# A change to a kernel

A Trainium2 kernel in raw Bass. Each change is traced through the code before it is run; then its result is given, and at the end why.

## The inputs

From the reference program:

~~~python
kernel_name = 'mk_adaln_ffn_d1_seqx_r8_3888e0'
~~~

The reference program's inputs, by name, type and shape:

~~~text
x: float32 [8, 128, 256]
cond_2048: float32 [8, 256]
L0_cond_Wq: float32 [128, 128]
L0_cond_Wk: float32 [128, 128]
L0_cond_Wv: float32 [128, 128]
L0_cond_b: float32 [1]
L0_ffn_w_gate: float32 [1024, 256]
L0_ffn_w_up: float32 [1024, 256]
L0_ffn_w_down: float32 [256, 1024]
L0_ffn_ln_weight: float32 [1024]
~~~

## The kernel

This version passes the check below. Parts that the changes do not touch are left out, as marked.

~~~python
import concourse.bass as bass
from concourse import mybir
from contextlib import ExitStack
B, C, T = 8, 128, 256
NH, DH = 16, 8
I = 1024
P = 128
NHP = NH // 2
QT = T // P
SPLITS = ((0, 0), (0, 1), (0, 2), (1, 0), (1, 1), (2, 0))
SLOTS = 8
MAX_ROWS = slice(5 * SLOTS + 6, 11 * SLOTS, SLOTS)
BIAS_ROWS = slice(5 * SLOTS + 7, 11 * SLOTS, SLOTS)
LOADS = 2 * len(SPLITS) + 2
SCALE = 1.0 / DH ** 0.5
NEG = 1.0e30
EPS = 1e-5
RMS_EPS = 1e-6
QMAX = 127.0
MAGIC = 12582912.0
GROUPS = (0, 1, 3, 5, B)
HEAD_COLS = 2 * (DH + 1)
PAIR_COLS = 2 * HEAD_COLS
BF16_ONES = 1.0019378662109375
LAG = 1
FIRST, LAST = -1, B
QK_SLOTS = {(-1, 3): 3, (-1, 5): 4, (0, 3): 5, (0, 5): 6, (2, 1): 7}
V_SLOTS = {(-1, 1): 1, (-1, 2): 2, (-1, 4): 3, (0, 1): 4, (1, 3): 5, (2, 3): 6, (3, 3): 7}
VALUES_AT = ((4, 5), (6,), (7,), (), (0,), (1,), (2,), (3,))
T_BANKS = 3
INTS_SLOT = (5, 3)
WEIGHT_SUM_SLOTS = {(-1, 2): (0,), (-1, 4): (1,), (-1, 6): (2,), (-1, 7): (3,), (0, 0): (4, 5)}
WEIGHT_TOTAL_SLOT = (1, 1)
EARLY = (("qk", 1), ("v", 0), ("qk", 2))
AHEAD = 3
KNOWN = B - 2
NP_RING = 8
RING = 4
def has(b):
    return 0 <= b < B
def steps(n):
    return range(8 if n < B else 4)
def extra_units(n, k):
    names = []
    if (n, k) in QK_SLOTS:
# ... lines 46 to 61 left out
def unit_numbers():
    order = list(EARLY)
    for n in range(FIRST, LAST + 1):
        for k in steps(n):
            pair = 8 * n + k - LAG
            ongoing = 0 <= pair < 8 * B
            halves = [("t", 2 * pair), ("t", 2 * pair + 1)] if ongoing else []
            if has(n + 1):
                order += halves[:1] + extra_units(n, k) + halves[1:]
# ... lines 71 to 74 left out
def adaln_ffn_kernel(nc, x, cond, wqkT, wvT, att_b, wgT, wuT, wdT, ln_w, out):
    f32 = mybir.dt.float32
    bf16 = mybir.dt.bfloat16
    ALU = mybir.AluOpType
    ACT = mybir.ActivationFunctionType
    AX = mybir.AxisListType
    bias_scr = nc.dram_tensor("bias_scr", (B, 2, 3, T), bf16).ap()
    ctx = ExitStack()
    with ctx:
        def sb(name, shape, dt):
            return ctx.enter_context(nc.sbuf_tensor(name, shape, dt))
        def pb(name, shape, dt):
            return ctx.enter_context(nc.psum_tensor(name, shape, dt))
        def sem(name):
            return ctx.enter_context(nc.semaphore(name))
# ... lines 90 to 100 left out
        ident_f = sb("ident_f", [P, P], f32)
# ... lines 102 to 128 left out
        w_inv = sb("w_inv", [P, 3], f32)
        ln_bc = sb("ln_bc", [P, I], f32)
        g_scale = sb("g_scale", [P, B], f32)
        g_half = sb("g_half", [P, B], f32)
        u_scale = sb("u_scale", [P, B], f32)
        u_sq = sb("u_sq", [P, B], f32)
        silu_g = sb("silu_g", [P, 2, 512], f32)
        hid = sb("hid", [P, 2, 2, 512], f32)
        hid_sq = sb("hid_sq", [P, I], f32)
        h_ssq = sb("h_ssq", [P, B], f32)
        hw = sb("hw", [P, 3, I], f32)
        h_amax = sb("h_amax", [P, B], f32)
        h_ms = sb("h_ms", [P, B], f32)
        half_neg = sb("half_neg", [P, 1], f32)
        h_rs = sb("h_rs", [P, B], f32)
        h_step = sb("h_step", [P, B], f32)
        u_down = sb("u_down", [P, B], f32)
        u_tmp = sb("u_tmp", [P, B], f32)
        u_eps = sb("u_eps", [P, B], f32)
        h_lim = sb("h_lim", [P, B], f32)
        h_qs = sb("h_qs", [P, B], f32)
        h_os = sb("h_os", [P, B], f32)
        h_m = sb("h_m", [P, 2, I], f32)
        h_T = sb("h_T", [P, 2, 8, P], bf16)
        o_sb = sb("o_sb", [P, 2, T], f32)
        s_ps = pb("s_ps", [P, 2, 2, 2, T], f32)
        t_ps = pb("t_ps", [P, T_BANKS, 2, T], f32)
        y_ps = pb("y_ps", [P, 512], f32)
        wqk_in = sem("wqk_in")
        wv_in = sem("wv_in")
        x_in = [sem(f"x_in{r}") for r in range(4)]
        mask_bc_in = [sem(f"mask_bc_in{r}") for r in range(4)]
        w_in = [sem(f"w_in{q}") for q in range(6)]
        ln_in = sem("ln_in")
        mask_in = sem("mask_in")
        bias_stored = sem("bias_stored")
# ... lines 165 to 183 left out
        unit_ready = sem("unit_ready")
        unit_free = [sem(f"unit_free{r}") for r in range(T_BANKS)]
        qk0_ready = sem("qk0_ready")
        q0_copied = sem("q0_copied")
# ... lines 188 to 190 left out
        pv_done = sem("pv_done")
        y_raw_ready = sem("y_raw_ready")
        yn_step = sem("yn_step")
        yq_scale = sem("yq_scale")
        scales_ready = sem("scales_ready")
        gu_ready = sem("gu_ready")
        silu_done = sem("silu_done")
        hid_done = sem("hid_done")
        sq_done = sem("sq_done")
        hw_done = sem("hw_done")
        amax_done = sem("amax_done")
        u_tmp_done = sem("u_tmp_done")
        step_done = sem("step_done")
        os_done = sem("os_done")
        hms_done = sem("hms_done")
        hs_pool = sem("hs_pool")
        gated = sem("gated")
        last_ints_ready = sem("last_ints_ready")
        last_ints_copied = sem("last_ints_copied")
        hm_done = sem("hm_done")
        hT_ready = sem("hT_ready")
        hT_copied = sem("hT_copied")
        down_ready = sem("down_ready")
        o_ready = sem("o_ready")
        unit = unit_numbers()
        def t_bank(u):
            return t_ps[:, u % T_BANKS].rearrange("p e t -> p (e t)")
        down_ps = [y_ps, t_bank(2)]
        def freed(name):
            return unit_free[unit[name] % T_BANKS]
        def wait_taken(engine, name):
            engine.wait_ge(freed(name), unit[name] // T_BANKS + 1)
        def load_part(queue, b, side, part):
            stack = (q_st, k_st)[side][b % RING]
            for slot in range(len(SPLITS)):
                if SPLITS[slot][side] == part:
                    queue.dma_start(stack[slot::SLOTS], parts[:, b % 2, side, part, :]).then_inc(stack_in[b % RING], 16)
        def load_mask(queue, r):
            b0, b1 = GROUPS[r], GROUPS[r + 1]
            queue.dma_start(mask_bc[:, b0:b1, :].rearrange("p b t -> p (b t)"),
                         cond[b0:b1].rearrange("b t -> (b t)").partition_broadcast(P)).then_inc(mask_bc_in[r], 16)
        def load_weights(queue, q):
            m, half = divmod(q, 2)
            n_a = (1, 1, 4)[m]
            src = (wgT, wuT, wdT)[m].rearrange("(h a p) n -> h p a n", p=P, a=n_a)[half]
            queue.dma_start(w_f[:, m, 1024 * half:1024 * half + 1024].rearrange("p (a n) -> p a n", a=n_a), src)\
              .then_inc(w_in[q], 16)
        def slot_number(n, k):
            return 8 * (n - (B - 1)) + k
        block = ctx.enter_context(nc.Block())
        @block.sync
        def _(sp):
            def load_x(r):
                b0, b1 = GROUPS[r], GROUPS[r + 1]
                sp.dma_start(x_sb[:, b0:b1, :], x[b0:b1].rearrange("b c t -> c b t")).then_inc(x_in[r], 16)
            def load_rows(b):
                if b < RING:
                    sp.wait_ge(q_zeroed, b + 1)
                    sp.wait_ge(k_zeroed, b + 1)
                    sp.wait_ge(small_const, 2)
                    sp.dma_start(q_st[b % RING][BIAS_ROWS], ones6[:, :, :].to_broadcast([6, NHP, T]))\
                      .then_inc(stack_in[b % RING], 16)
                else:
                    sp.wait_ge(unit_ready, unit["t", 16 * (b - RING + 1) - 1] + 1)
                    sp.dma_start(q_st[b % RING][MAX_ROWS], zeros6[:, :, :].to_broadcast([6, NHP, T]))\
                      .then_inc(stack_in[b % RING], 16)
            def load_bias(b):
                if b == 0:
                    sp.wait_ge(bias_stored, 16)
                sp.dma_start(k_st[b % RING][BIAS_ROWS],
                             bias_scr[b].rearrange("i k t -> (i k) t").unsqueeze(1).to_broadcast([6, NHP, T]))\
                  .then_inc(stack_in[b % RING], 16)
            def load_high(b, side):
                sp.wait_ge(hi_ready, b + 1)
                load_part(sp, b, side, 0)
            def load_low(b, sides):
                for part in (1, 2):
                    sp.wait_ge(parts_step, 3 * b + 1 + part)
                    for side in sides:
                        load_part(sp, b, side, part)
            def load_max_rows(b, tau):
                g = 2 * b + tau
                wait_taken(sp, ("rows", g))
                sp.dma_start(q_st[b % RING][MAX_ROWS, 4 * tau:4 * tau + 4, :], nm_rows[:, g % 2, :])\
                  .then_inc(nm_in[g % 2], 16)
# ... lines 276 to 288 left out
            for n in range(FIRST, LAST + 1):
# ... lines 290 to 295 left out
                if n == 3:
                    sp.dma_start(ln_bc[:, :], ln_w.partition_broadcast(P)).then_inc(ln_in, 16)
                if has(n + 2):
                    load_high(n + 2, 1)
# ... lines 300 to 314 left out
        def _(pool):
# ... lines 316 to 318 left out
            pool.memset(ident_b[:, :], 0.0).then_inc(ident_ready, 1)
            pool.memset(ident_f[:, :], 0.0).then_inc(ident_ready, 1)
            pool.wait_ge(mask_in, 32)
            pool.tensor_scalar(bias_t[:, 0, :], mask8[:, :], -1.0, NEG / SCALE, ALU.add, ALU.mult).then_inc(bias_step, 1)
            pool.tensor_scalar(bias_t[:, 1, :], mask8[:, :], b8[:, 0:1], 1.0 / SCALE, ALU.mult, ALU.mult)\
                .then_inc(bias_step, 1)
            pool.wait_ge(bias_step, 2)
            pool.tensor_tensor(bias_t[:, 0, :], bias_t[:, 0, :], bias_t[:, 1, :], ALU.add).then_inc(bias_step, 1)
            pool.wait_ge(bias_step, 3)
            pool.tensor_scalar(bias_parts[:, 0, 0, :], bias_t[:, 0, :], 1.0, 1.0, ALU.mult, ALU.mult).then_inc(bias_step, 1)
# ... lines 329 to 341 left out
            def negate_maxes(b, tau):
# ... lines 343 to 347 left out
                if g:
                    pool.wait_ge(unit_ready, unit["rows", g - 1] + 1)
                pool.tensor_scalar(part[0], m, -1.0, 1.0, ALU.mult, ALU.mult).then_inc(nm_step, 1)
                pool.wait_ge(nm_step, 5 * g + 1)
                pool.tensor_tensor(r[0], m, part[0], ALU.add).then_inc(nm_step, 1)
                pool.wait_ge(nm_step, 5 * g + 2)
                pool.tensor_scalar(part[1], r[0], -1.0, 1.0, ALU.mult, ALU.mult).then_inc(nm_step, 1)
                pool.wait_ge(nm_step, 5 * g + 3)
                pool.tensor_tensor(r[1], r[0], part[1], ALU.add).then_inc(nm_step, 1)
                pool.wait_ge(nm_step, 5 * g + 4)
                pool.tensor_scalar(part[2], r[1], -1.0, 1.0, ALU.mult, ALU.mult).then_inc(nm_step, 1)
# ... lines 359 to 376 left out
            def quantize_weights(step):
                m, k = divmod(step, 3)
                if k == 0:
                    pool.wait_ge(wscale_step, 3)
                    pool.wait_ge(abs_done, 6)
                    pool.tensor_scalar(w_f[:, m, :], w_f[:, m, :], w_inv[:, m:m + 1], MAGIC, ALU.mult, ALU.add)\
                        .then_inc(w_rounded, 1)
                elif k == 1:
                    pool.wait_ge(w_rounded, m + 1)
                    pool.tensor_scalar(w_f[:, m, :], w_f[:, m, :], MAGIC + 1.0, MAGIC - 1.0, ALU.min, ALU.max)\
                        .then_inc(w_clipped, 1)
                else:
                    pool.wait_ge(w_clipped, m + 1)
                    pool.tensor_scalar(w_q[:, m, :], w_f[:, m, :], 1.0, -MAGIC, ALU.mult, ALU.add)\
                        .then_inc(w_ready, 1)
            weight_steps = {2: ((), (0,)), 3: ((), (1,)), 4: ((), (2,)), 5: ((3, 4), (5,)), 6: ((6, 7), (8,))}
            split_parts(1)
            for n in range(FIRST, LAST + 1):
                if has(n):
                    negate_maxes(n, 1)
                if has(n + 3):
                    split_parts(n + 3)
                for step in weight_steps.get(n, ((), ()))[0]:
                    quantize_weights(step)
                if has(n + 1):
                    negate_maxes(n + 1, 0)
                for step in weight_steps.get(n, ((), ()))[1]:
                    quantize_weights(step)
            pool.wait_ge(ln_in, 16)
            def weight_hidden(u):
                b, f = divmod(u, 2)
                pool.wait_ge(hid_done, u + 1)
                if b >= 3:
                    pool.wait_ge(hm_done, 2 * b - 4)
                pool.tensor_tensor(hw[:, b % 3, 512 * f:512 * f + 512], hid[:, b % 2, f, :],
                                   ln_bc[:, 512 * f:512 * f + 512], ALU.mult).then_inc(hw_done, 1)
            def hidden_rms(b):
                c = slice(b, b + 1)
                pool.wait_ge(hms_done, b + 1)
                pool.tensor_tensor(h_rs[:, c], h_ms[:, c], half_neg[:, :], ALU.pow).then_inc(hs_pool, 1)
                pool.wait_ge(hs_pool, 2 * b + 1)
                pool.tensor_scalar(h_lim[:, c], h_ms[:, c], h_rs[:, c], u_eps[:, c], ALU.mult, ALU.mult)\
                    .then_inc(hs_pool, 1)
            for b in range(B + 1):
                if b < B:
                    weight_hidden(2 * b)
                if b >= 1:
                    hidden_rms(b - 1)
                if b < B:
                    weight_hidden(2 * b + 1)
        @block.scalar
        def _(act):
            def take(name):
                act.wait_ge(unit_ready, unit[name] + 1)
                return t_bank(unit[name])
            def exponentials(t):
                src = take(("t", t))
                if t >= NP_RING:
                    act.wait_ge(pv_done, (t - NP_RING) // 2 + 1)
                act.activation(probs[:, t % NP_RING].rearrange("p e t -> p (e t)"), src, ACT.Exp, scale=SCALE)\
                   .then_inc(freed(("t", t)), 1)
            def copy_qk(b):
                src = take(("qk", b))
                if b >= 4:
                    act.wait_ge(parts_step, 3 * (b - 4) + 1)
                act.activation(qk_f[:, b % 4].rearrange("p a t -> p (a t)"), src, ACT.Copy)\
                   .then_inc(freed(("qk", b)), 1)
            def place_values(b):
                src = take(("v", b))
                vv = src[:, 0:QT * C].rearrange("p (a s d) -> p a s d", s=2, d=DH)
                dst = v_pad[:, b].rearrange("p k a (s n) -> p (k a) s n", s=2)
                act.activation(dst[:, :, :, 0:DH], vv, ACT.Copy).then_inc(freed(("v", b)), 1)
            def copy_max_rows(g):
                src = take(("rows", g))
                if g >= 2:
                    act.wait_ge(nm_in[g % 2], 16 * (g // 2))
                act.activation(nm_rows[:, g % 2, :], src.bitcast(bf16)[0:24, 0:QT * P], ACT.Copy)\
                   .then_inc(freed(("rows", g)), 1)
            def quantize_y(b):
                act.wait_ge(yq_scale, 3 * b + 3)
                if b:
                    act.wait_ge(unit_ready, unit["ints", b - 1] + 1)
                src = take(("ych", b))
                act.activation(y_m[:, :], src[:, 0:T], ACT.Copy, bias=MAGIC, scale=y_qs[:, b:b + 1])\
                    .then_inc(freed(("ych", b)), 1)
            def copy_y_ints(b):
                src = take(("ints", b))
                act.activation(ffn_x[:, :, b, :], src[:, 0:T].rearrange("p (a c) -> p a c", a=QT), ACT.Copy, bias=-MAGIC)\
                    .then_inc(freed(("ints", b)), 1)
            def copy_y(b):
                act.wait_ge(pv_done, 8 * (b + 1))
                if b:
                    act.wait_ge(unit_ready, unit["ypos", b - 1] + 1)
                act.activation(y_raw[:, :, :].rearrange("p a t -> p (a t)"), y_ps[:, :], ACT.Copy)\
                    .then_inc(y_raw_ready, 1)
            def sum_weights(q):
                m, part = divmod(q, 2)
                act.wait_ge(w_in[q], 16)
                if q:
                    act.wait_ge(abs_done, q)
                act.activation(hid_sq[:, :], w_f[:, m, 1024 * part:1024 * part + 1024], ACT.Abs,
                               accum_out=w_abs[:, q:q + 1]).then_inc(abs_done, 1)
# ... lines 479 to 495 left out
            def tanh_unit(u):
                b, f = divmod(u, 2)
                if u == 0:
                    act.wait_ge(scales_ready, 6)
                act.wait_ge(gu_ready, u + 1)
                if u >= 2:
                    act.wait_ge(hid_done, u - 1)
                act.activation(silu_g[:, f, :], s_ps[:, f, 0].rearrange("p a t -> p (a t)"), ACT.Tanh,
                               scale=g_half[:, b:b + 1]).then_inc(silu_done, 1)
            def silu_unit(u):
                b, f = divmod(u, 2)
                if b == KNOWN:
                    act.wait_ge(scales_ready, 12)
                act.wait_ge(gu_ready, u + 1)
                act.wait_ge(hid_done, u - 1)
                act.activation(silu_g[:, f, :], s_ps[:, f, 0].rearrange("p a t -> p (a t)"), ACT.Silu,
                               scale=g_scale[:, b:b + 1]).then_inc(silu_done, 1)
            def square_hidden(b):
                act.wait_ge(hid_done, 2 * b + 2)
                if b:
                    act.wait_ge(sq_done, b)
                act.activation(hid_sq[:, :], hid[:, b % 2].rearrange("p f n -> p (f n)"), ACT.Square,
                               accum_out=h_ssq[:, b:b + 1]).then_inc(sq_done, 1)
            def hidden_mean(b):
                act.wait_ge(sq_done, b + 1)
                act.activation(h_ms[:, b:b + 1], h_ssq[:, b:b + 1], ACT.Copy, bias=RMS_EPS, scale=u_sq[:, b:b + 1])\
                    .then_inc(hms_done, 1)
            def copy_last_ints():
                act.wait_ge(last_ints_ready, 1)
                act.activation(ffn_x[:, :, B - 1, :], t_bank(2)[:, 0:T].rearrange("p (a c) -> p a c", a=QT), ACT.Copy,
                               bias=-MAGIC).then_inc(last_ints_copied, 1)
            def copy_hidden_t(b, f):
                act.wait_ge(hT_ready, 2 * b + f + 1)
                if b >= 2 and f == 0:
                    act.wait_ge(down_ready, b - 1)
                act.activation(h_T[:, b % 2, 4 * f:4 * f + 4].rearrange("p a t -> p (a t)"), t_bank(f), ACT.Copy,
                               bias=-MAGIC).then_inc(hT_copied, 1)
            for n in range(FIRST, LAST + 1):
                for k in steps(n):
# ... lines 535 to 538 left out
                    if k == 0 and has(n - 2):
                        quantize_y(n - 2)
                    if ongoing:
                        exponentials(2 * pair)
# ... lines 543 to 557 left out
                    if ongoing and has(n + 1):
                        exponentials(2 * pair + 1)
                    for q in WEIGHT_SUM_SLOTS.get((n, k), ()):
                        sum_weights(q)
                    s = slot_number(n, k)
                    if 0 < s and s % 2:
                        tanh_unit(s // 2)
                    if s in (5, 9):
                        square_hidden(s // 4 - 1)
                    if s in (7, 11):
                        hidden_mean(s // 4 - 1)
            for b in range(AHEAD, B + 3):
                if b < B:
                    silu_unit(2 * b)
                if has(b - 1):
                    square_hidden(b - 1)
                if b < B:
                    silu_unit(2 * b + 1)
                if has(b - 1):
                    hidden_mean(b - 1)
                if b == AHEAD:
                    quantize_y(B - 1)
                if b == AHEAD + 1:
                    copy_last_ints()
                if has(b - 3):
                    copy_hidden_t(b - 3, 0)
                    copy_hidden_t(b - 3, 1)
        @block.vector
        def _(dve):
            def clear_stacks(r):
                dve.memset(q_st[r][:, :, :].rearrange("p h t -> p (h t)").bitcast(f32), 0.0).then_inc(q_zeroed, 1)
                dve.memset(k_st[r][:, :, :].rearrange("p h t -> p (h t)").bitcast(f32), BF16_ONES).then_inc(k_zeroed, 1)
            clear_stacks(0)
            blocks = v_pad[:, :, :, :, :].rearrange("p b k a n -> p (b k a) n")
            dve.memset(blocks[:, :, DH + 1:HEAD_COLS], 0.0).then_inc(v_zeroed, 1)
            heads = v_pad[:, :, :, :, :].rearrange("p b k a (s n) -> p (b k a s) n", s=2)
# ... lines 594 to 609 left out
            def mean_weights():
                wait_taken(dve, ("total", 0))
                dve.tensor_reduce(w_sums[:, :], w_tot[:, :].rearrange("p (m q) -> p m q", q=2), AX.X, ALU.add)\
                   .then_inc(wscale_step, 1)
                dve.wait_ge(wscale_step, 1)
                dve.tensor_scalar(w_mean[:, :], w_sums[:, :], 1.0 / (I * T), EPS, ALU.mult, ALU.max)\
                   .then_inc(wscale_step, 1)
                dve.wait_ge(wscale_step, 2)
                dve.reciprocal(w_inv[:, :], w_mean[:, :]).then_inc(wscale_step, 1)
            def normalize_y(b):
                u = unit["ypos", b]
                y = t_bank(u).rearrange("p (a n) -> p a n", n=32)[:, :, 0:2 * (DH + 1)]
                y = y.rearrange("p a (s n) -> p a s n", s=2)
                dve.wait_ge(unit_ready, u + 1)
                dve.reciprocal(y_rec[:, :, :].unsqueeze(3), y[:, :, :, DH:DH + 1]).then_inc(yn_step, 1)
                dve.wait_ge(yn_step, b + 1)
                if b:
                    dve.wait_ge(unit_ready, unit["ych", b - 1] + 1)
                dve.tensor_tensor(y_n[:, :, :].rearrange("p q (a s d) -> p (q a) s d", s=2, d=DH), y[:, :, :, 0:DH],
                                  y_rec[:, :, :].unsqueeze(3).to_broadcast([P, 16, 2, DH]), ALU.mult)\
                   .then_inc(freed(("ypos", b)), 1)
            def scale_y(b):
                u = unit["ych", b]
                dve.wait_ge(unit_ready, u + 1)
                dve.tensor_reduce(y_amax[:, b:b + 1], t_bank(u)[:, 0:T], AX.X, ALU.max,
                                  apply_absolute_value=True).then_inc(yq_scale, 1)
                dve.wait_ge(yq_scale, 3 * b + 1)
                dve.tensor_scalar(y_step[:, b:b + 1], y_amax[:, b:b + 1], EPS, 1.0 / QMAX, ALU.max, ALU.mult)\
                   .then_inc(yq_scale, 1)
                dve.wait_ge(yq_scale, 3 * b + 2)
                dve.reciprocal(y_qs[:, b:b + 1], y_step[:, b:b + 1]).then_inc(yq_scale, 1)
            def scale_tokens(g):
                c = slice(0, KNOWN) if g == 0 else slice(KNOWN, B)
                dve.tensor_scalar(g_scale[:, c], y_step[:, c], w_mean[:, 0:1], None, ALU.mult).then_inc(scales_ready, 1)
                dve.tensor_scalar(g_half[:, c], y_step[:, c], w_mean[:, 0:1], 0.5, ALU.mult, ALU.mult)\
                   .then_inc(scales_ready, 1)
                dve.tensor_scalar(u_scale[:, c], y_step[:, c], w_mean[:, 1:2], None, ALU.mult).then_inc(scales_ready, 1)
                dve.wait_ge(scales_ready, 6 * g + 3)
                dve.scalar_tensor_tensor(out=u_sq[:, c], in0=u_scale[:, c], scalar=1.0 / I, in1=u_scale[:, c],
                                         op0=ALU.mult, op1=ALU.mult).then_inc(scales_ready, 1)
                dve.tensor_scalar(u_down[:, c], u_scale[:, c], w_mean[:, 2:3], None, ALU.mult).then_inc(scales_ready, 1)
                dve.tensor_scalar(u_tmp[:, c], u_scale[:, c], 1.0 / EPS, None, ALU.mult).then_inc(u_tmp_done, 1)
                dve.wait_ge(u_tmp_done, g + 1)
                dve.reciprocal(u_eps[:, c], u_tmp[:, c]).then_inc(scales_ready, 1)
            def tanh_gate_times_up(u):
                b, f = divmod(u, 2)
                dve.wait_ge(silu_done, u + 1)
                dve.scalar_tensor_tensor(out=silu_g[:, f, :], in0=silu_g[:, f, :], scalar=1.0,
                                         in1=s_ps[:, f, 0].rearrange("p a t -> p (a t)"), op0=ALU.add, op1=ALU.mult)\
                   .then_inc(gated, 1)
                dve.wait_ge(gated, u + 1)
                if b >= 2:
                    dve.wait_ge(hw_done, u - 3)
                    dve.wait_ge(sq_done, b - 1)
                dve.scalar_tensor_tensor(out=hid[:, b % 2, f, :], in0=silu_g[:, f, :], scalar=g_half[:, b:b + 1],
                                         in1=s_ps[:, f, 1].rearrange("p a t -> p (a t)"), op0=ALU.mult, op1=ALU.mult)\
                   .then_inc(hid_done, 1)
            def gate_times_up(u):
                b, f = divmod(u, 2)
                dve.wait_ge(silu_done, u + 1)
                if b >= 2:
                    dve.wait_ge(hw_done, u - 3)
                    dve.wait_ge(sq_done, b - 1)
                dve.tensor_tensor(hid[:, b % 2, f, :], silu_g[:, f, :], s_ps[:, f, 1].rearrange("p a t -> p (a t)"),
                                  ALU.mult).then_inc(hid_done, 1)
            def hidden_maximum(b):
                dve.wait_ge(hw_done, 2 * b + 2)
                dve.tensor_reduce(h_amax[:, b:b + 1], hw[:, b % 3, :], AX.X, ALU.max, apply_absolute_value=True)\
                   .then_inc(amax_done, 1)
            def hidden_steps(b, k):
                c = slice(b, b + 1)
                if k == 0:
                    dve.wait_ge(hs_pool, 2 * b + 2)
                    dve.wait_ge(amax_done, b + 1)
                    dve.tensor_scalar(h_step[:, c], h_amax[:, c], h_lim[:, c], 1.0 / QMAX, ALU.max, ALU.mult)\
                       .then_inc(step_done, 1)
                elif k == 1:
                    dve.wait_ge(step_done, 2 * b + 1)
                    dve.reciprocal(h_qs[:, c], h_step[:, c]).then_inc(step_done, 1)
                elif k == 2:
                    dve.wait_ge(step_done, 2 * b + 2)
                    if b >= 2:
                        dve.wait_ge(hT_ready, 2 * b - 2)
                    for f in range(2):
                        cols = slice(512 * f, 512 * f + 512)
                        dve.tensor_scalar(h_m[:, b % 2, cols], hw[:, b % 3, cols], h_qs[:, c], MAGIC, ALU.mult, ALU.add)\
                           .then_inc(hm_done, 1)
                else:
                    dve.tensor_scalar(h_os[:, c], h_step[:, c], h_rs[:, c], u_down[:, c], ALU.mult, ALU.mult)\
                       .then_inc(os_done, 1)
            def add_residual(b):
                dve.wait_ge(down_ready, b + 1)
                dve.wait_ge(os_done, b + 1)
                if b >= 2:
                    dve.wait_ge(out_done[b % 2], 16 * (b // 2))
                dve.scalar_tensor_tensor(out=o_sb[:, b % 2, :], in0=down_ps[b % 2][:, 0:T], scalar=h_os[:, b:b + 1],
                                         in1=x_sb[:, b, :], op0=ALU.mult, op1=ALU.add).then_inc(o_ready, 1)
            for n in range(FIRST, LAST + 1):
                for k in steps(n):
# ... lines 709 to 714 left out
                    if has(n + 1):
                        b = n + 1
                        c = 8 * b + k
                        v, qt = divmod(k, 2)
                        tau, s = divmod(v, 2)
                        dve.wait_ge(s_ready, c + 1)
                        if b >= 2 and k % 4 == 0:
                            dve.wait_ge(nm_step, 5 * (2 * (b - 2) + tau) + 5)
                        dst = maxes[:, b % 2, tau, 8 * qt:8 * qt + 8].rearrange("p (i s e) -> p i s e", s=2, e=2)
                        dve.tensor_reduce(dst[:, :, s, :], s_ps[:, c % 2], AX.X, ALU.max).then_inc(s_maxed, 1)
                    s = slot_number(n, k)
                    if s == 0:
                        scale_tokens(0)
                    if 0 < s and s % 2:
                        u = s // 2
                        tanh_gate_times_up(u)
                        if u == 4:
                            hidden_steps(0, 0)
                            hidden_steps(0, 1)
                        if u in (2, 4):
                            hidden_maximum(u // 2 - 1)
                        if u == 5:
                            hidden_steps(0, 2)
                            hidden_steps(0, 3)
            normalize_y(B - 1)
            for b in range(AHEAD, B + 5):
                if b < B:
                    gate_times_up(2 * b)
                if b == AHEAD:
                    scale_y(B - 1)
                if has(b - 2):
                    hidden_steps(b - 2, 0)
                    hidden_steps(b - 2, 1)
                if has(b - 5):
                    add_residual(b - 5)
                if has(b - 1):
                    hidden_maximum(b - 1)
                if b < B:
                    gate_times_up(2 * b + 1)
                if b == AHEAD:
                    scale_tokens(1)
                if has(b - 2):
                    hidden_steps(b - 2, 2)
                    hidden_steps(b - 2, 3)
        @block.tensor
        def _(pe):
            def give(name):
                u = unit[name]
                if u >= T_BANKS:
                    pe.wait_ge(unit_free[u % T_BANKS], u // T_BANKS)
                return t_bank(u)
            def add_weight_sums():
                dst = give(("total", 0))
                pe.wait_ge(small_const, 4)
                pe.wait_ge(abs_done, 6)
                pe.matmul(dst[:, 0:6], ones_f[:, :], w_abs[:, :], start=True, stop=True).then_inc(unit_ready, 1)
            def project_qk(b):
                dst = give(("qk", b))
                if b in GROUPS:
                    pe.wait_ge(x_in[GROUPS.index(b)], 16)
                for side in range(2):
                    last = pe.matmul(dst[:, side * T:side * T + T], wqk_sb[:, side, :], x_sb[:, b, :],
                                     start=True, stop=True)
                last.then_inc(unit_ready, 1)
            def project_v(b):
                dst = give(("v", b))
                if b == 0:
                    pe.wait_ge(wv_in, 16)
                for kt in range(QT):
                    last = pe.matmul(dst[:, kt * C:kt * C + C], x_sb[:, b, kt * P:kt * P + P], wv_sb[:, :],
                                     start=True, stop=True)
                last.then_inc(unit_ready, 1)
            def scores(b, k, i, e):
                v, qt = divmod(k, 2)
                c = 8 * b + k
                if i == 0 and e == 0:
# ... lines 791 to 800 left out
            def scores_t(pair, i, e):
# ... lines 802 to 809 left out
                if e == 0:
                    pe.wait_ge(unit_free[u % T_BANKS], u // T_BANKS)
                rows = slice(64 * i, 64 * i + 64)
                mm = pe.matmul(t_ps[:, u % T_BANKS, e, :], k_st[b % RING][rows, hp, kt * P:kt * P + P],
# ... lines 814 to 835 left out
            def transpose_maxes(g):
                dst = give(("rows", g)).bitcast(bf16)
                pe.wait_ge(ident_ready, 4)
                pe.wait_ge(nm_step, 5 * g + 5)
                for qt in range(QT):
                    last = pe.transpose(dst[0:24, qt * P:qt * P + P],
                                        nm_parts[:, qt].rearrange("p i k h -> p (i k h)"), ident_b[:, :])
                last.then_inc(unit_ready, 1)
            def y_to_positions(b):
                dst = give(("ypos", b))
                pe.wait_ge(y_raw_ready, b + 1)
                for qt in range(QT):
                    for tau in range(2):
                        a = 2 * qt + tau
                        last = pe.transpose(dst[:, a * P:a * P + P], y_raw[:, tau, qt * P:qt * P + P], ident_f[:, :])
                last.then_inc(unit_ready, 1)
            def y_to_channels(b):
                dst = give(("ych", b))
                wait_taken(pe, ("ypos", b))
                for qt in range(QT):
                    last = pe.transpose(dst[:, qt * P:qt * P + P], y_n[:, qt, :], ident_f[:, :])
                last.then_inc(unit_ready, 1)
            def y_ints_to_positions(b):
                dst = give(("ints", b))
                wait_taken(pe, ("ych", b))
                for tt in range(QT):
                    last = pe.transpose(dst[:, tt * P:tt * P + P], y_m[:, tt * P:tt * P + P], ident_f[:, :])
                last.then_inc(unit_ready, 1)
            def keep_array_busy(times):
                for _ in range(times):
                    pe.matmul(y_ps[:, :], idle_rows[:, 0:P], idle_rows[:, :],
                              start=True, stop=True)
# ... lines 868 to 879 left out
            keep_array_busy(8)
            def gate_and_up(u):
                b, f = divmod(u, 2)
                if u == 0:
                    pe.wait_ge(w_ready, 2)
                    pe.wait_ge(s_maxed, 8 * B)
                if b < B - 1:
                    wait_taken(pe, ("ints", b))
                else:
                    pe.wait_ge(last_ints_copied, 1)
                if u >= 2:
                    pe.wait_ge(hid_done, u - 1)
                for m in range(2):
                    for a in range(QT):
                        last = pe.matmul(s_ps[:, f, m].rearrange("p a t -> p (a t)"), ffn_x[:, a, b, :],
                                         w_q[:, m, a * I + 512 * f:a * I + 512 * f + 512],
                                         start=(a == 0), stop=(a == QT - 1))
                last.then_inc(gu_ready, 1)
            def transpose_hidden(b, f):
                pe.wait_ge(hm_done, 2 * b + f + 1)
                if b == 0 and f == 0:
                    for r in range(T_BANKS):
                        pe.wait_ge(unit_free[r], len(range(r, len(unit), T_BANKS)))
                if b:
                    pe.wait_ge(hT_copied, 2 * b + f - 1)
                for c in range(4):
                    last = pe.transpose(t_bank(f)[:, c * P:c * P + P],
                                        h_m[:, b % 2, 512 * f + c * P:512 * f + c * P + P], ident_f[:, :])
                last.then_inc(hT_ready, 1)
            def last_ints_to_positions():
                for r in range(T_BANKS):
                    pe.wait_ge(unit_free[r], len(range(r, len(unit), T_BANKS)))
                for tt in range(QT):
                    last = pe.transpose(t_bank(2)[:, tt * P:tt * P + P], y_m[:, tt * P:tt * P + P], ident_f[:, :])
                last.then_inc(last_ints_ready, 1)
            def down(b):
                pe.wait_ge(hT_copied, 2 * b + 2)
                if b == 0:
                    pe.wait_ge(w_ready, 3)
                    pe.wait_ge(y_raw_ready, B)
                if b == 1:
                    pe.wait_ge(last_ints_copied, 1)
                if b >= 2:
                    pe.wait_ge(o_ready, b - 1)
                for c in range(8):
                    last = pe.matmul(down_ps[b % 2][:, 0:T], h_T[:, b % 2, c, :], w_q[:, 2, c * T:c * T + T],
                                     start=(c == 0), stop=(c == 7))
                last.then_inc(down_ready, 1)
            def due_values(n, k):
                b = n - (k < 3)
                for w in VALUES_AT[k]:
                    if has(b):
                        values(8 * b + w)
            for n in range(FIRST, LAST + 1):
                for k in steps(n):
# ... lines 935 to 968 left out
                    for e in range(2):
                        if together:
                            scores(n + 1, k, 1, e)
                            scores_t(pair, 0, e)
                    s = slot_number(n, k)
                    if s >= 0 and s % 2 == 0:
                        gate_and_up(s // 2)
            gate_and_up(2 * AHEAD)
            y_to_positions(B - 1)
            for b in range(AHEAD, B + 4):
                if b < B:
                    gate_and_up(2 * b + 1)
                if b == AHEAD:
                    y_to_channels(B - 1)
                if b + 1 < B:
                    gate_and_up(2 * b + 2)
                if b == AHEAD + 1:
                    last_ints_to_positions()
                if has(b - 3):
                    transpose_hidden(b - 3, 0)
                if has(b - 4):
                    down(b - 4)
                if has(b - 3):
                    transpose_hidden(b - 3, 1)
_INS = ["x", "cond", "wqkT", "wvT", "att_b", "wgT", "wuT", "wdT", "ln_w"]
def kernel(x, cond_2048, L0_cond_Wq, L0_cond_Wk, L0_cond_Wv, L0_cond_b, L0_ffn_w_gate, L0_ffn_w_up,
           L0_ffn_w_down, L0_ffn_ln_weight):
    import numpy as np
    import concourse.bacc as bacc
    from concourse.bass_utils import run_bass_kernel_spmd as run
    def by_row_order(w):
        w = np.asarray(w).reshape(2, 2, 2, 2, DH, C)
        return np.ascontiguousarray(w.transpose(5, 1, 4, 0, 3, 2).reshape(C, C))
    def t(w):
        return np.ascontiguousarray(np.asarray(w).T)
    wqkT = np.concatenate([by_row_order(L0_cond_Wq), by_row_order(L0_cond_Wk)], axis=1)
    given = [np.ascontiguousarray(x), np.ascontiguousarray(cond_2048), wqkT, t(L0_cond_Wv), np.ascontiguousarray(L0_cond_b), t(L0_ffn_w_gate),
             t(L0_ffn_w_up), t(L0_ffn_w_down), np.ascontiguousarray(L0_ffn_ln_weight)]
    nc = bacc.Bacc("TRN2", target_bir_lowering=False, num_devices=1)
    arrays, args = {}, []
    for name, a in zip(_INS, given):
        arrays["in_" + name] = a
        args.append(nc.dram_tensor("in_" + name, a.shape, mybir.dt.from_np(a.dtype), kind="ExternalInput").ap())
    out = nc.dram_tensor("out_0", (B, C, T), mybir.dt.float32, kind="ExternalOutput").ap()
    adaln_ffn_kernel(nc, *args, out)
    return run(nc, [arrays], core_ids=[0]).results[0]["out_0"]
~~~

## The check

Each version is built for the chip and then run in the instruction-level simulator with its race detector on. The run must end, and the outputs must be finite and agree with the reference within bounds. A version can fail by a data race, a semaphore race, a deadlock, NaN or inf, wrong values, a read of memory that it has not written, or a refusal by the build. The simulator fills memory that was never written with NaN and refuses most reads of bytes that still belong to an earlier tile.

## Change 1, to the kernel above

~~~diff
--- before.py
+++ after.py
@@ -33,6 +33,7 @@
 WEIGHT_TOTAL_SLOT = (1, 1)
 EARLY = (("qk", 1), ("v", 0), ("qk", 2))
 AHEAD = 3
+HIDDEN_T_AT = {3: (1,), 4: (2,), 5: (3, 4), 6: (5,), 7: (6,)}
 KNOWN = B - 2
 NP_RING = 8
 RING = 4
@@ -148,7 +149,7 @@
         h_lim = sb("h_lim", [P, B], f32)
         h_qs = sb("h_qs", [P, B], f32)
         h_os = sb("h_os", [P, B], f32)
-        h_m = sb("h_m", [P, 2, I], f32)
+        h_m = sb("h_m", [P, 3, I], f32)
         h_T = sb("h_T", [P, 2, 8, P], bf16)
         o_sb = sb("o_sb", [P, 2, T], f32)
         s_ps = pb("s_ps", [P, 2, 2, 2, T], f32)
@@ -197,7 +198,8 @@
         silu_done = sem("silu_done")
         hid_done = sem("hid_done")
         sq_done = sem("sq_done")
-        hw_done = sem("hw_done")
+        low_product = sem("low_product")
+        high_product = sem("high_product")
         amax_done = sem("amax_done")
         u_tmp_done = sem("u_tmp_done")
         step_done = sem("step_done")
@@ -208,6 +210,7 @@
         last_ints_ready = sem("last_ints_ready")
         last_ints_copied = sem("last_ints_copied")
         hm_done = sem("hm_done")
+        last_hm_done = sem("last_hm_done")
         hT_ready = sem("hT_ready")
         hT_copied = sem("hT_copied")
         down_ready = sem("down_ready")
@@ -403,13 +406,12 @@
                 for step in weight_steps.get(n, ((), ()))[1]:
                     quantize_weights(step)
             pool.wait_ge(ln_in, 16)
-            def weight_hidden(u):
-                b, f = divmod(u, 2)
-                pool.wait_ge(hid_done, u + 1)
+            def weight_low_half(b):
+                pool.wait_ge(hid_done, 2 * b + 1)
                 if b >= 3:
-                    pool.wait_ge(hm_done, 2 * b - 4)
-                pool.tensor_tensor(hw[:, b % 3, 512 * f:512 * f + 512], hid[:, b % 2, f, :],
-                                   ln_bc[:, 512 * f:512 * f + 512], ALU.mult).then_inc(hw_done, 1)
+                    pool.wait_ge(hm_done, b - 2)
+                pool.tensor_tensor(hw[:, b % 3, 0:512], hid[:, b % 2, 0, :], ln_bc[:, 0:512], ALU.mult)\
+                    .then_inc(low_product, 1)
             def hidden_rms(b):
                 c = slice(b, b + 1)
                 pool.wait_ge(hms_done, b + 1)
@@ -417,13 +419,24 @@
                 pool.wait_ge(hs_pool, 2 * b + 1)
                 pool.tensor_scalar(h_lim[:, c], h_ms[:, c], h_rs[:, c], u_eps[:, c], ALU.mult, ALU.mult)\
                     .then_inc(hs_pool, 1)
-            for b in range(B + 1):
-                if b < B:
-                    weight_hidden(2 * b)
-                if b >= 1:
-                    hidden_rms(b - 1)
-                if b < B:
-                    weight_hidden(2 * b + 1)
+            def round_hidden(b):
+                pool.wait_ge(step_done, 2 * b + 2)
+                if b >= 3:
+                    pool.wait_ge(hT_ready, 2 * b - 4)
+                pool.tensor_scalar(h_m[:, b % 3, :], hw[:, b % 3, :], h_qs[:, b:b + 1], MAGIC, ALU.mult, ALU.add)\
+                    .then_inc(hm_done, 1)
+            weight_low_half(0)
+            weight_low_half(1)
+            hidden_rms(0)
+            weight_low_half(2)
+            round_hidden(0)
+            hidden_rms(1)
+            round_hidden(1)
+            hidden_rms(2)
+            for b in range(AHEAD, B):
+                weight_low_half(b)
+                round_hidden(b - 1)
+                hidden_rms(b)
         @block.scalar
         def _(act):
             def take(name):
@@ -564,24 +577,28 @@
                         tanh_unit(s // 2)
                     if s in (5, 9):
                         square_hidden(s // 4 - 1)
-                    if s in (7, 11):
                         hidden_mean(s // 4 - 1)
-            for b in range(AHEAD, B + 3):
-                if b < B:
-                    silu_unit(2 * b)
-                if has(b - 1):
-                    square_hidden(b - 1)
-                if b < B:
-                    silu_unit(2 * b + 1)
-                if has(b - 1):
-                    hidden_mean(b - 1)
-                if b == AHEAD:
-                    quantize_y(B - 1)
-                if b == AHEAD + 1:
+            def take_hidden_t(b):
+                copy_hidden_t(b, 0)
+                copy_hidden_t(b, 1)
+            silu_unit(2 * AHEAD)
+            square_hidden(AHEAD - 1)
+            hidden_mean(AHEAD - 1)
+            silu_unit(2 * AHEAD + 1)
+            quantize_y(B - 1)
+            for b in range(AHEAD, B):
+                square_hidden(b)
+                hidden_mean(b)
+                if b + 1 == AHEAD + 1:
+                    take_hidden_t(0)
+                if b + 1 == B - 1:
                     copy_last_ints()
-                if has(b - 3):
-                    copy_hidden_t(b - 3, 0)
-                    copy_hidden_t(b - 3, 1)
+                if b + 1 < B:
+                    silu_unit(2 * b + 2)
+                    silu_unit(2 * b + 3)
+                for c in HIDDEN_T_AT[b]:
+                    take_hidden_t(c)
+            take_hidden_t(B - 1)
         @block.vector
         def _(dve):
             def clear_stacks(r):
@@ -659,7 +676,7 @@
                    .then_inc(gated, 1)
                 dve.wait_ge(gated, u + 1)
                 if b >= 2:
-                    dve.wait_ge(hw_done, u - 3)
+                    dve.wait_ge((low_product, high_product)[f], b - 1)
                     dve.wait_ge(sq_done, b - 1)
                 dve.scalar_tensor_tensor(out=hid[:, b % 2, f, :], in0=silu_g[:, f, :], scalar=g_half[:, b:b + 1],
                                          in1=s_ps[:, f, 1].rearrange("p a t -> p (a t)"), op0=ALU.mult, op1=ALU.mult)\
@@ -668,35 +685,41 @@
                 b, f = divmod(u, 2)
                 dve.wait_ge(silu_done, u + 1)
                 if b >= 2:
-                    dve.wait_ge(hw_done, u - 3)
+                    dve.wait_ge((low_product, high_product)[f], b - 1)
                     dve.wait_ge(sq_done, b - 1)
                 dve.tensor_tensor(hid[:, b % 2, f, :], silu_g[:, f, :], s_ps[:, f, 1].rearrange("p a t -> p (a t)"),
                                   ALU.mult).then_inc(hid_done, 1)
+            def weight_high_half(b):
+                dve.wait_ge(hid_done, 2 * b + 2)
+                if b == 0:
+                    dve.wait_ge(ln_in, 16)
+                if b >= 3:
+                    dve.wait_ge(hm_done, b - 2)
+                dve.tensor_tensor(hw[:, b % 3, 512:I], hid[:, b % 2, 1, :], ln_bc[:, 512:I], ALU.mult)\
+                   .then_inc(high_product, 1)
             def hidden_maximum(b):
-                dve.wait_ge(hw_done, 2 * b + 2)
+                dve.wait_ge(low_product, b + 1)
+                dve.wait_ge(high_product, b + 1)
                 dve.tensor_reduce(h_amax[:, b:b + 1], hw[:, b % 3, :], AX.X, ALU.max, apply_absolute_value=True)\
                    .then_inc(amax_done, 1)
-            def hidden_steps(b, k):
+            def hidden_steps(b):
                 c = slice(b, b + 1)
-                if k == 0:
-                    dve.wait_ge(hs_pool, 2 * b + 2)
-                    dve.wait_ge(amax_done, b + 1)
-                    dve.tensor_scalar(h_step[:, c], h_amax[:, c], h_lim[:, c], 1.0 / QMAX, ALU.max, ALU.mult)\
-                       .then_inc(step_done, 1)
-                elif k == 1:
-                    dve.wait_ge(step_done, 2 * b + 1)
-                    dve.reciprocal(h_qs[:, c], h_step[:, c]).then_inc(step_done, 1)
-                elif k == 2:
-                    dve.wait_ge(step_done, 2 * b + 2)
-                    if b >= 2:
-                        dve.wait_ge(hT_ready, 2 * b - 2)
-                    for f in range(2):
-                        cols = slice(512 * f, 512 * f + 512)
-                        dve.tensor_scalar(h_m[:, b % 2, cols], hw[:, b % 3, cols], h_qs[:, c], MAGIC, ALU.mult, ALU.add)\
-                           .then_inc(hm_done, 1)
-                else:
-                    dve.tensor_scalar(h_os[:, c], h_step[:, c], h_rs[:, c], u_down[:, c], ALU.mult, ALU.mult)\
-                       .then_inc(os_done, 1)
+                dve.wait_ge(hs_pool, 2 * b + 2)
+                dve.wait_ge(amax_done, b + 1)
+                dve.tensor_scalar(h_step[:, c], h_amax[:, c], h_lim[:, c], 1.0 / QMAX, ALU.max, ALU.mult)\
+                   .then_inc(step_done, 1)
+                dve.wait_ge(step_done, 2 * b + 1)
+                dve.reciprocal(h_qs[:, c], h_step[:, c]).then_inc(step_done, 1)
+                dve.tensor_scalar(h_os[:, c], h_step[:, c], h_rs[:, c], u_down[:, c], ALU.mult, ALU.mult)\
+                   .then_inc(os_done, 1)
+            def round_last_hidden():
+                b = B - 1
+                dve.wait_ge(step_done, 2 * b + 2)
+                dve.wait_ge(hT_ready, 2 * b - 4)
+                for f in range(2):
+                    cols = slice(512 * f, 512 * f + 512)
+                    dve.tensor_scalar(h_m[:, b % 3, cols], hw[:, b % 3, cols], h_qs[:, b:b + 1], MAGIC,
+                                      ALU.mult, ALU.add).then_inc(last_hm_done, 1)
             def add_residual(b):
                 dve.wait_ge(down_ready, b + 1)
                 dve.wait_ge(os_done, b + 1)
@@ -728,34 +751,33 @@
                     if 0 < s and s % 2:
                         u = s // 2
                         tanh_gate_times_up(u)
+                        if u % 2:
+                            weight_high_half(u // 2)
                         if u == 4:
-                            hidden_steps(0, 0)
-                            hidden_steps(0, 1)
+                            hidden_steps(0)
                         if u in (2, 4):
                             hidden_maximum(u // 2 - 1)
                         if u == 5:
-                            hidden_steps(0, 2)
-                            hidden_steps(0, 3)
+                            hidden_steps(1)
             normalize_y(B - 1)
-            for b in range(AHEAD, B + 5):
-                if b < B:
-                    gate_times_up(2 * b)
+            hidden_maximum(AHEAD - 1)
+            for b in range(AHEAD, B):
+                gate_times_up(2 * b)
                 if b == AHEAD:
                     scale_y(B - 1)
-                if has(b - 2):
-                    hidden_steps(b - 2, 0)
-                    hidden_steps(b - 2, 1)
-                if has(b - 5):
-                    add_residual(b - 5)
-                if has(b - 1):
-                    hidden_maximum(b - 1)
-                if b < B:
-                    gate_times_up(2 * b + 1)
+                hidden_steps(b - 1)
+                gate_times_up(2 * b + 1)
+                weight_high_half(b)
                 if b == AHEAD:
                     scale_tokens(1)
-                if has(b - 2):
-                    hidden_steps(b - 2, 2)
-                    hidden_steps(b - 2, 3)
+                if has(b - 4):
+                    add_residual(b - 4)
+                hidden_maximum(b)
+            add_residual(B - 4)
+            hidden_steps(B - 1)
+            round_last_hidden()
+            for b in range(B - 3, B):
+                add_residual(b)
         @block.tensor
         def _(pe):
             def give(name):
@@ -896,19 +918,20 @@
                                          start=(a == 0), stop=(a == QT - 1))
                 last.then_inc(gu_ready, 1)
             def transpose_hidden(b, f):
-                pe.wait_ge(hm_done, 2 * b + f + 1)
-                if b == 0 and f == 0:
-                    for r in range(T_BANKS):
-                        pe.wait_ge(unit_free[r], len(range(r, len(unit), T_BANKS)))
+                if b < B - 1:
+                    pe.wait_ge(hm_done, b + 1)
+                else:
+                    pe.wait_ge(last_hm_done, f + 1)
+                if b == 0:
+                    pe.wait_ge(unit_free[f], len(range(f, len(unit), T_BANKS)))
                 if b:
                     pe.wait_ge(hT_copied, 2 * b + f - 1)
                 for c in range(4):
                     last = pe.transpose(t_bank(f)[:, c * P:c * P + P],
-                                        h_m[:, b % 2, 512 * f + c * P:512 * f + c * P + P], ident_f[:, :])
+                                        h_m[:, b % 3, 512 * f + c * P:512 * f + c * P + P], ident_f[:, :])
                 last.then_inc(hT_ready, 1)
             def last_ints_to_positions():
-                for r in range(T_BANKS):
-                    pe.wait_ge(unit_free[r], len(range(r, len(unit), T_BANKS)))
+                pe.wait_ge(unit_free[2], len(range(2, len(unit), T_BANKS)))
                 for tt in range(QT):
                     last = pe.transpose(t_bank(2)[:, tt * P:tt * P + P], y_m[:, tt * P:tt * P + P], ident_f[:, :])
                 last.then_inc(last_ints_ready, 1)
@@ -975,21 +998,26 @@
                         gate_and_up(s // 2)
             gate_and_up(2 * AHEAD)
             y_to_positions(B - 1)
-            for b in range(AHEAD, B + 4):
-                if b < B:
-                    gate_and_up(2 * b + 1)
+            gate_and_up(2 * AHEAD + 1)
+            for b in range(AHEAD, B):
                 if b == AHEAD:
                     y_to_channels(B - 1)
+                if b == AHEAD:
+                    transpose_hidden(0, 0)
+                    transpose_hidden(0, 1)
+                if b + 1 == B - 1:
+                    last_ints_to_positions()
                 if b + 1 < B:
                     gate_and_up(2 * b + 2)
-                if b == AHEAD + 1:
-                    last_ints_to_positions()
-                if has(b - 3):
-                    transpose_hidden(b - 3, 0)
-                if has(b - 4):
-                    down(b - 4)
-                if has(b - 3):
-                    transpose_hidden(b - 3, 1)
+                    gate_and_up(2 * b + 3)
+                for c in HIDDEN_T_AT[b]:
+                    down(c - 1)
+                    transpose_hidden(c, 0)
+                    transpose_hidden(c, 1)
+            down(B - 2)
+            transpose_hidden(B - 1, 0)
+            transpose_hidden(B - 1, 1)
+            down(B - 1)
 _INS = ["x", "cond", "wqkT", "wvT", "att_b", "wgT", "wuT", "wdT", "ln_w"]
 def kernel(x, cond_2048, L0_cond_Wq, L0_cond_Wk, L0_cond_Wv, L0_cond_b, L0_ffn_w_gate, L0_ffn_w_up,
            L0_ffn_w_down, L0_ffn_ln_weight):
~~~

### Trace

1. Hunks in order.
- `HIDDEN_T_AT` is a new table keyed by b = 3..7.
- `h_m` goes from 2 to 3 slots of I fp32, which is 4096 bytes more per partition.
- `hw_done` becomes `low_product` and `high_product`; `last_hm_done` is new.
- Pool: `weight_hidden` becomes `weight_low_half`, `round_hidden` is added, and the order is unrolled.
- ACT: `hidden_mean` moves to s 5 and 9. The tail loop is rewritten with `take_hidden_t`, and `copy_last_ints` moves to `b + 1 == B - 1`.
- DVE: the `hid` reuse waits are renamed. `weight_high_half` and `round_last_hidden` are added, `hidden_steps` is merged, and the tail loop is rewritten.
- PE: `transpose_hidden` and `last_ints_to_positions` wait per bank, `h_m` is indexed by `b % 3`, and the tail loop is rewritten. `down` is in no hunk.

2. Space and operands. The declarations are partly left out, so no total can be formed; 4 KiB of growth is small. The semaphore count rises by two. `round_hidden` is a Pool `tensor_scalar` on SBUF with a `[P,1]` scalar, the same form as `quantize_weights` with `w_inv`. It touches no PSUM, which the Trainium skill forbids Pool. Operands are legal.

3. Is `hw` written and read in order? The low half is written by Pool and the high half by DVE. `hidden_maximum(b)` waits `low_product` and `high_product` >= b+1. `round_hidden(b)` waits `step_done` >= 2b+2, which comes after the maximum of b through `amax_done`, so it sees both halves. For reuse, `weight_low_half(3)` and `weight_high_half(3)` wait `hm_done` >= 1, the rounding of 0, and that itself follows the maximum of 0. For b = 7 both wait `hm_done` >= 5, the rounding of 4. Slot 7 % 3 = 1 was last used by 4. Closed.

4. Does the three-slot `h_m` get overwritten early? `round_hidden(3)` waits `hT_ready` >= 2, both transposes of 0. `round_hidden(6)` waits 8, both of 3. `round_last_hidden` waits 10, both of 4, and uses slot 1. The transposes read `h_m[:, b % 3, ...]`; blocks 0..6 wait `hm_done` >= b+1, and block 7 waits `last_hm_done` >= f+1. Each counter has one producing engine. Closed by those waits.

5. Is `hid` still protected? `hid[:, b % 2, f]` is read by Pool (f = 0), DVE (f = 1) and ACT's square. For b = 2, DVE waits `low_product` or `high_product` >= 1 and `sq_done` >= 1; for b = 7, counts of 6. New reader `weight_high_half(b)` waits `hid_done` >= 2b+2, and for b = 0 also `ln_in` >= 16. Closed.

6. `hidden_steps` reads `h_step` after `step_done` >= 2b+1, and `h_rs` after `hs_pool` >= 2b+2. `u_down` is DVE's own earlier write. Is it complete? `hidden_rms` waits `hms_done`, set by ACT after `scales_ready` >= 6, or 12 from b = 6 on. That chain orders it, so nothing is taken from same-queue order alone.

7. Do the bank waits still cover the units? `transpose_hidden(0, f)` waits for every unit of bank f; `last_ints_to_positions` waits for every unit of bank 2. The last intake of `ych` 7 is `quantize_y(B - 1)` on ACT, placed before `take_hidden_t(0)`. PE has waited banks 0 and 1 by then, so `y_m` is complete when the last transpose reads it, whichever bank `ych` 7 used (`unit_numbers` is partly left out, and the point does not depend on it). Closed.

8. Run the queues up to the tail.
- PE: G0..G5, G6, ypos7, G7.
- ACT: tanh 0..5 with square and mean 0 and 1, silu6, square and mean 2, silu7, `quantize_y(7)`.
- DVE: u 0..5; hi0, max0, hi1, steps0, max1, hi2, steps1, `normalize_y(7)`, max2, gt6, `scale_y(7)`, steps2, gt7, hi3, `scale_tokens(1)`, max3.
- Pool: low0, low1, rms0, low2, round0, rms1, round1, rms2, low3, round2, rms3.

Is there a cycle here? steps0 needs rms0, which needs mean0 at s = 5, which needs `hid_done` >= 2. steps1 needs rms1, behind round0, which needs steps0. steps2 needs rms2, which needs mean2, which ACT issues before silu7. None points backwards.

9. PE at b = 3: ych7, T0 (needs round0), G8 and G9 (`hid_done` >= 7 and 8), then `HIDDEN_T_AT[3] = (1,)`: `down(0)` and T1. `down(0)` waits `hT_copied` >= 2, from `take_hidden_t(0)`, which ACT issues before silu8. T1 waits `hm_done` >= 2. ACT then does silu8, silu9 and take1. All can proceed.

10. PE at b = 4: `b + 1 == B - 1` reads 5 == 7, false, so no last ints. G10 and G11 issue after `hid_done` 9 and 10. Then `HIDDEN_T_AT[4] = (2,)` calls `down(1)`. Its unchanged body contains `if b == 1: pe.wait_ge(last_ints_copied, 1)`. Who raises that? Only `copy_last_ints` on ACT, which waits `last_ints_ready` >= 1. That is raised only by `last_ints_to_positions` on PE, now called where `b + 1 == B - 1`, at b = 6. In PE program order that is two iterations after `down(1)`.

11. Could PE pass the wait? The Trainium skill's page on TensorE limits reordering to weight loads pulled ahead of in-flight matmuls; matmuls start in program order. The transposes that feed `last_ints_ready` sit behind a blocked wait in PE's stream, so they never issue. In the kernel before the change, last ints ran at b = 4 (AHEAD + 1) and `down(1)` at b = 5, so the wait was met there. The move turned it around.

12. The other queues confirm the stall. ACT goes square4, mean4, silu10, silu11, then `take_hidden_t(2)` wants `hT_ready` >= 5, and T2 is behind `down(1)`. DVE reaches `add_residual(1)`, which wants `down_ready` >= 2. Pool reaches rms5, which wants `hms_done` >= 6 from ACT's mean5. ACT never gets to `copy_last_ints`, and would find `last_ints_ready` at 0 anyway.

13. Remaining places. `down(0)` uses `y_ps` after `y_raw_ready` >= 8, and T1 into bank 0 waits `hT_copied` >= 1; both are ordered. No race was found in the part that executes before the stall.

14. The one fault is certain on every schedule: PE waits in `down(1)` for a semaphore whose only increment, on ACT, needs work that is later in PE's own stream. The forecast is a hang before any output is complete.

Verdict before the run: it deadlocks (chance of passing: 2 in 100).

### Result

The version deadlocked.

~~~text
DeadlockException: Deadlock detected!
simulate(): machine quiescent with 23 timeline(s) still parked — deadlock:
  Core 0: PE waits for ACT, ACT waits for PE.
  Core 0: PE is stuck at I-3314 (Matmult, kernel.py:948): last_ints_copied (Sem171) is 0 and must be >= 1. ACT I-
~~~

## Trying a fix

Step 10 found this. PE's stuck Matmult I-3314 is in `down(1)`; the message's `last_ints_copied` (Sem171), at 0 with 1 needed, is raised only after the PE work placed at b = 6. Both queues need that handover before `down(1)`, which shares `t_bank(2)`; dropping the wait would expose the bank.

~~~diff
--- before.py
+++ after.py
@@ -592,5 +592,5 @@
                 if b + 1 == AHEAD + 1:
                     take_hidden_t(0)
-                if b + 1 == B - 1:
+                if b == AHEAD + 1:
                     copy_last_ints()
                 if b + 1 < B:
@@ -1006,5 +1006,5 @@
                     transpose_hidden(0, 0)
                     transpose_hidden(0, 1)
-                if b + 1 == B - 1:
+                if b == AHEAD + 1:
                     last_ints_to_positions()
                 if b + 1 < B:
~~~

At b = 4 PE transposes into bank 2 and ACT copies it out before silu10, so `down(1)` finds count 1. All three banks have been waited by then, so `y_m` is complete. No count or space changes. The `o_ready`, `hT_copied`, `hm_done` and `down_ready` waits through b = 7 all point backwards. The remaining risk is a race in the part of the tail that the first run never reached. Chance of passing: 90 in 100.

The patched version passed the check.

The check confirms that both queues now finish and that outputs agree in the simulator; the patched version was not run on a chip. The patch cures the fault and adds no wait. It gives up one part of the change, the late placement of the last ints: their transposes and copy now precede G10, G11 and silu10. No run tested either hunk alone, and no further place shows the slip.

## Why change 1 failed

A wait can be met only if its increment does not itself depend, through any queue, on getting past that wait. `down(1)` writes `down_ps[1]`, which is `t_bank(2)`, the bank that the last ints pass through, and its wait on `last_ints_copied` guards that bank. With that wait in place, both PE's transposes and ACT's copy must precede `down(1)`. Before the change both stood at `AHEAD + 1`.

A chip would hang as well, by the code. The Trainium skill's page on hangs lists an unsatisfiable set of semaphore waits as a cause.

The trace in hindsight. Steps 10 and 11 decided it, and step 12's order of ACT's work shows why moving the PE call alone would not be enough: `take_hidden_t(2)` would still hold ACT before its copy.

Step 7 holds, and two waits carry it. The wait on bank 2 in `last_ints_to_positions` completes the three banks. ACT's order also reaches PE: `down(0)`, which PE issues before the last ints, waits for copies that ACT issues after `quantize_y(B - 1)`.

The patched version's pass agrees with the orderings found in steps 3 to 6.

To carry over. When a change moves a producer to a later trip of an unrolled loop, list the unchanged functions that wait on its semaphore. For each such wait, follow what the increment needs through every engine's order, and check that none of it stands behind that wait.
